# A change to a kernel

A Trainium2 kernel in raw Bass. Each change is traced through the code before it is run; then its result is given, and at the end why.

## The inputs

From the reference program:

~~~python
kernel_name = 'mk_flamingo_gated_d2_seqx_r8_9fe5d6'
~~~

The reference program's inputs, by name, type and shape:

~~~text
x: float32 [16, 64, 256]
ctx_512: float32 [16, 64, 64]
g_xattn: float32 [2]
g_ffn: float32 [2]
L0_xattn_Wq: float32 [2048, 256]
L0_xattn_w_kc_q: float32 [16, 128, 192]
L0_xattn_w_kc_kv: float32 [16, 128, 64]
L0_xattn_W_qr: float32 [16, 192, 64]
L0_xattn_W_kr: float32 [16, 64, 64]
L0_xattn_Wo: float32 [256, 2048]
L0_ffn_router_gate: float32 [8, 256]
L0_ffn_expert_gate_up: float32 [8, 256, 256]
L0_ffn_expert_down: float32 [8, 128, 256]
L1_xattn_Wq: float32 [2048, 256]
L1_xattn_w_kc_q: float32 [16, 128, 192]
L1_xattn_w_kc_kv: float32 [16, 128, 64]
L1_xattn_W_qr: float32 [16, 192, 64]
L1_xattn_W_kr: float32 [16, 64, 64]
L1_xattn_Wo: float32 [256, 2048]
L1_ffn_Wr: float32 [16, 256]
L1_ffn_bias: float32 [16]
L1_ffn_Wg: float32 [16, 256, 128]
L1_ffn_Wu: float32 [16, 256, 128]
L1_ffn_Wd: float32 [16, 128, 256]
L1_ffn_sWg: float32 [256, 128]
L1_ffn_sWu: float32 [256, 128]
L1_ffn_sWd: float32 [128, 256]
~~~

## The kernel

This version passes the check below. Parts that the changes do not touch are left out, as marked.

~~~python
from contextlib import ExitStack
import numpy as np
import concourse.bass as bass
from concourse import mybir
P = 128
NB, S, DM = 16, 64, 256
L, DC = 64, 64
H, K, DQ, R = 16, 128, 192, 64
HP = H // 2
TOK = NB * S
NT = TOK // P
NCH = DM // P
# ... lines 13 to 39 left out
def build(nc, x, kvT, kvTrot, kv, cosT, sinT, cosR, sinR, cosQ, sinQ, attn0, attn1, ffn0, ffn1,
          router0, router1, bias1, gates, ident_d, iota_d, tables, out):
    with ExitStack() as ctx:
        def sb(name, shape, dt=F32):
            return ctx.enter_context(nc.sbuf_tensor(name, shape, dt))
        def split(name, shape):
            return [sb(f"{name}_{part}", shape, F32R) for part in ("hi", "lo")]
        def sem(name):
            return ctx.enter_context(nc.semaphore(name))
        (SQC, SQS, SWF, SWG, SWD, SW, SA, SKBD, SG, SPROBS, SVBD, SPT, SLAB) = columns(
            2 * TOK, 2 * TOK, 2 * PACKF, 4 * GU, 4 * DM, 2 * 2048, 4 * 2 * DQ, NB * 2 * L, TOK, NT * 2 * L,
            2 * NB * 2 * DC, 2 * HP * TOK)
# ... lines 52 to 54 left out
        def split_at(name, shape, word, step):
            return [at_word(f"{name}_{part}", shape, word + k * step, F32R) for k, part in enumerate(("hi", "lo"))]
        X = sb("X", [P, NT, DM])
        xs = split("xs", [P, NCH, TOK])
        ident = sb("ident", [P, P])
        kbd = at_word("kbd", [P, NB, 2 * L], SKBD)
        values = at_word("values", [P, NB, DC], SVBD)
# ... lines 62 to 77 left out
        cosQ_s, sinQ_s = sb("cosQ_s", [P, 3, S]), sb("sinQ_s", [P, 3, S])
# ... lines 79 to 93 left out
        rope_scratch = at_word("rope_scratch", [P, NB, L], SPT + HP * TOK)
        kvT_s, kvTrot_s = probs[:].rearrange("p t a l -> p (t a) l"), rope_scratch[:]
        kv_s = [WF[u][:, 0:HALF].rearrange("p (b l) -> p b l", b=NB // 2) for u in range(2)]
        rope_s = [kvTrot_s[:, u * NB // 2:(u + 1) * NB // 2] for u in range(2)]
# ... lines 98 to 151 left out
        psum = [ctx.enter_context(nc.psum_tensor(f"ps{n}", [P, HALF], F32)) for n in range(8)]
# ... lines 153 to 158 left out
        context_step = sem("context_step")
# ... lines 160 to 170 left out
        class AttnSems:
            def __init__(s, n):
                p = f"at{n}_"
# ... lines 174 to 191 left out
        class FfnSems:
            def __init__(s, n):
                p = f"ff{n}_"
                s.w = [sem(f"{p}w{u}") for u in range(2)]
                s.ghi, s.wg = sem(p + "ghi"), sem(p + "wg")
                s.dhi, s.wd = sem(p + "dhi"), sem(p + "wd")
# ... lines 198 to 228 left out
        CONTEXT_ORDER = [b for k in range(NB // 2) for b in (k, k + NB // 2)]
        def context_bank(b):
            return (2 * (b % 8) + b // 8) % 8
# ... lines 232 to 234 left out
        at = [AttnSems(n) for n in range(2)]
# ... lines 236 to 241 left out
        def _(sp):
            def row(a, n):
                return a[bass.ds(n, 1)].rearrange("a p c -> (a p) c")
            def load_query_part(n, u, src):
                cut = (WO0, WO1)[n]
                sp.dma_start(W[u][:, 0:cut], src[:, 0:cut]).then_inc(at[n].w[u], 16)
            def load_output_part(n, u, src):
                cut, end = ((WO0, PACK0), (WO1, PACK1))[n]
                sp.dma_start(W[u][:, cut:end], src[:, cut:end]).then_inc(at[n].wo[u], 16)
# ... lines 251 to 258 left out
            sp.dma_start(ident[:], ident_d).then_inc(ident_loaded, 16)
# ... lines 260 to 265 left out
            for dst, src in ((kvT_s, kvT.rearrange("p (b l) -> p b l", b=NB)), (cosT_s[:], cosT),
                             (kvTrot_s, kvTrot.rearrange("p (b l) -> p b l", b=NB)), (sinT_s[:], sinT)):
                sp.dma_start(dst, src).then_inc(context_cols_loaded, 16)
            for dst, src in (*((kv_s[u], kv.rearrange("p (h b l) -> h p b l", h=2, b=NB // 2)[u]) for u in range(2)),
# ... lines 270 to 275 left out
            with sp.Fori(0, HP // 2 - 1) as j:
                for u in range(2):
                    sp.wait_ge(at[0].g, 4 * j + 2 * u + 2)
                    load_query_part(0, u, row(attn0, 2 * j + 2 + u))
                    sp.wait_ge(at[0].n, 2 * j + u + 1)
# ... lines 281 to 283 left out
                sp.dma_start(WF[u][:], ffn0[u]).then_inc(ff[0].w[u], 16)
            for u in range(2):
                sp.wait_ge(at[0].n, HP - 1 + u)
                load_pair(1, u, attn1[u])
            sp.wait_ge(zeros_ready, 2)
            spare = NBLK - 2 * TOK // P
            sp.dma_start(y_dram[2 * TOK:NBLK * P].rearrange("(b p) d -> p b d", p=P),
                         no_rows[:].unsqueeze(1).to_broadcast([P, spare, DM])).then_inc(rows_cleared, 16)
            with sp.Fori(0, (EXPERTS[0] - 2) // 2) as j:
                for u in range(2):
                    sp.wait_ge(ff[0].wd, 2 * j + u + 1)
                    sp.dma_start(WF[u][:], row(ffn0, 2 * j + 2 + u)).then_inc(ff[0].w[u], 16)
            def load_experts(k):
                first, end = WGROUPS[k]
                sp.dma_start(WE_raw[:, first:end, 1, :], ffn1[first:end].rearrange("e p c -> p e c")).then_inc(
                    sparse.w[k], 16)
            sp.wait_ge(ff[0].x, NT * EXPERTS[0])
            sp.dma_start(WS_raw[:], ffn1[E1]).then_inc(sparse.ws, 16)
            load_experts(0)
            with sp.Fori(0, HP // 2 - 1) as j:
                for u in range(2):
                    sp.wait_ge(at[1].m, 2 * j + u + 1)
                    load_query_part(1, u, row(attn1, 2 * j + 2 + u))
                    sp.wait_ge(at[1].n, 2 * j + u + 1)
                    load_output_part(1, u, row(attn1, 2 * j + 2 + u))
            sp.wait_ge(at[1].n, HP)
            load_experts(1)
            sp.wait_ge(at[1].t, 2 * HP)
            sp.wait_ge(at[1].s, 2 * HP)
            load_experts(2)
            sp.wait_ge(at[1].c, NB)
            load_experts(3)
            sp.wait_ge(at[1].o, NT // 2)
            load_experts(4)
            sp.wait_ge(at[1].o, NT)
            sp.dma_start(table[:], tables).then_inc(sparse.table, 16)
            xrows = xn_dram.rearrange("(t p) d -> p t d", p=P)
            for g in range(2):
                sp.wait_ge(ln[3].xn, ln[3].before + 2 * g + 2)
                sp.wait_ge(ln[3].xn_act, ln[3].before + 2 * g + 2)
                sp.dma_start(xrows[:, 4 * g:4 * g + 4, :], xn[:, 4 * g:4 * g + 4, :]).then_inc(sparse.xn[g], 16)
            sp.wait_ge(rows_cleared, 16)
            for i in range(NPAIR):
                nb = width(i)
                sp.wait_ge(sparse.by, i + 1)
                sp.dma_start(y_dram[first_of(i) * P:(first_of(i) + nb) * P].rearrange("(b p) d -> p b d", p=P),
                             yout[:, i % YB, 0:nb * DM].rearrange("p (b d) -> p b d", b=nb)).then_inc(
                    sparse.y_out[i % YB], 16)
            ov = out.rearrange("(t p) d -> p t d", p=P)
            for t in range(NT):
                sp.wait_ge(sparse.x, 3 * NT - 2 * (NT - 1 - t))
                sp.dma_start(ov[:, t, :], X[:, t, :]).then_inc(out_written, 16)
            sp.wait_ge(out_written, 16 * NT)
        @block.gpsimd
        def _(pool):
            nc.gpsimd.memset(kbd[:], 0.0).then_inc(zeros_ready, 1)
            nc.gpsimd.memset(no_rows[:], 0.0).then_inc(zeros_ready, 1)
            def for_batches(tbl, count):
                return tbl.unsqueeze(1).to_broadcast([P, count, tbl.shape[1]])
            def step(dst, a, b, op):
                nc.gpsimd.tensor_tensor(dst, a, b, op).then_inc(context_step, 1)
            def rope_cols():
                pool.wait_ge(context_cols_loaded, 16 * 4)
                pool.wait_ge(ln[0].xn, ln[0].before + 4)
                step(kvT_s, kvT_s, for_batches(cosT_s[:], NB), ALU.mult)
                step(kvTrot_s, kvTrot_s, for_batches(sinT_s[:], NB), ALU.mult)
                pool.wait_ge(context_step, 2)
                step(kvT_s, kvT_s, kvTrot_s, ALU.add)
            def rope_rows():
                hd = DC // 2
                pool.wait_ge(context_step, 3)
                pool.wait_ge(context_rows_loaded, 16 * 4)
                for u in range(2):
                    for lo, hi in ((0, hd), (hd, 0)):
                        step(rope_s[u][:, :, lo:lo + hd], kv_s[u][:, :, hi:hi + hd],
                             for_batches(sinR_s[:, lo:lo + hd], NB // 2), ALU.mult)
                pool.wait_ge(context_step, 7)
                for u in range(2):
                    step(kv_s[u], kv_s[u], for_batches(cosR_s[:], NB // 2), ALU.mult)
                for u in range(2):
# ... lines 364 to 370 stand in the diff
                    nc.gpsimd.tensor_copy(kbd[rows, later, new], kbd[rows, later, old]).then_inc(context_step, 1)
                pool.wait_ge(context_step, KEYS_MOVED)
                nc.gpsimd.memset(kbd[0:DC, later, 0:L], 0.0).then_inc(kbd_ready, 1)
                nc.gpsimd.memset(kbd[DC:P, later, L:2 * L], 0.0).then_inc(kbd_ready, 1)
                pool.wait_ge(kbd_ready, 3)
            def turned_queries(i):
                for h in range(2):
                    tk = slice(h * HALF, (h + 1) * HALF)
                    pool.wait_ge(at[0].q_ev, 6 * i + 3 * h + 2)
                    for j in range(2):
                        nc.gpsimd.tensor_tensor(qc[:, j, tk], qc[:, j, tk], qs[:, 1 - j, tk],
                                                ALU.add).then_inc(at[0].turned, 1)
            def normalise(s):
                def pair(i):
                    for h in range(2):
                        pool.wait_ge(s.rec, 2 * i + h + 1)
                        part = probs[:, 4 * h:4 * h + 4]
                        nc.gpsimd.tensor_tensor(
                            part, part, rowrec[:, 4 * h:4 * h + 4, :].unsqueeze(3).to_broadcast([P, 4, 2, L]),
                            ALU.mult).then_inc(s.p, 1)
                if s is at[0]:
                    with pool.Fori(1, HP) as i:
                        turned_queries(i)
                        pair(i - 1)
                    return
                first = WGROUPS[0][1]
                pair(0)
                lower_weights(WS[1][:], WS_raw[:], WS[0][:], 1)
                with pool.Fori(0, first) as e:
                    pair(e + 1)
                    lo, raw, hi = (w[:, bass.ds(e, 1), part, :].rearrange("p a c -> p (a c)")
                                   for w, part in ((WE, 1), (WE_raw, 1), (WE, 0)))
                    lower_weights(lo, raw, hi, e + 2)
                with pool.Fori(first + 1, HP - 1) as i:
                    pair(i)
            def lower_weights(dst, raw, upper, count):
                pool.wait_ge(sparse.whi, count)
                nc.gpsimd.tensor_tensor(dst, raw, upper.bitcast(F32), ALU.subtract).then_inc(sparse.wlo, 1)
            def whole_stream(n, h, dst):
                pool.wait_ge(ln[n].lo, ln[n].before + 2 * h + 2)
                hi, lo = (part[:, :, h * HALF:(h + 1) * HALF].bitcast(F32) for part in xs)
                nc.gpsimd.tensor_tensor(dst[:, :, h * HALF:(h + 1) * HALF], hi, lo, ALU.add).then_inc(ln[n].whole, 1)
            def lower_parts(n):
                s = ff[n]
                def gate_up(e, u):
                    pool.wait_ge(s.ghi, e + 1)
                    nc.gpsimd.tensor_tensor(WG[u][1][:], WF[u][:, 0:GU], WG[u][0][:].bitcast(F32),
                                            ALU.subtract).then_inc(s.wg, 1)
                def down(e, u):
                    pool.wait_ge(s.dhi, e + 1)
                    nc.gpsimd.tensor_tensor(WD[u][1][:], WF[u][:, GU:PACKF], WD[u][0][:].bitcast(F32),
                                            ALU.subtract).then_inc(s.wd, 1)
                def hidden_lower(k, u, h, pair):
                    pool.wait_ge(s.hhi, k + 1)
                    nc.gpsimd.tensor_tensor(hT[u][1][:, h * HALF:(h + 1) * HALF], hid[:, pair, :],
                                            hT[u][0][:, h * HALF:(h + 1) * HALF].bitcast(F32),
                                            ALU.subtract).then_inc(s.h, 1)
                def body(i, u, gu=True, d=True):
                    hidden_lower(2 * i, u, 0, 0)
                    hidden_lower(2 * i + 1, u, 1, 1)
                    if gu:
                        gate_up(i + 2, u)
                    if d:
                        down(i + 1, 1 - u)
# ... lines 435 to 440 stand in the diff
                hidden_lower(1, 1, 0, 1)
                hidden_lower(2, 0, 1, 0)
                gate_up(2, 0)
                gate_up(3, 1)
                hidden_lower(3, 1, 1, 1)
                down(2, 0)
                ne = EXPERTS[n]
                pairs = (ne - 4) // 2
                with pool.Fori(0, pairs) as j:
                    body(2 * j + 2, 0)
                    body(2 * j + 3, 1)
                for i in range(2 * pairs + 2, ne - 1):
                    body(i, i % 2, gu=i + 2 < ne, d=i + 1 < ne)
                hidden_lower(2 * ne - 2, (ne - 1) % 2, 0, 0)
            def sparse_ffn():
                s = sparse
                def expert_lower(e):
                    lower_weights(WE[:, e, 1, :], WE_raw[:, e, 1, :], WE[:, e, 0, :], e + 2)
                def hidden_lower(h):
                    pool.wait_ge(s.hhi, h + 1)
                    cols = slice(h * HALF, (h + 1) * HALF)
                    nc.gpsimd.tensor_tensor(hT1[1][:, cols], hid1[:, h, :], hT1[0][:, cols].bitcast(F32),
                                            ALU.subtract).then_inc(s.h, 1)
                for e in range(WGROUPS[0][1], E1):
                    expert_lower(e)
                hidden_lower(0)
                pool.wait_ge(s.routed_dve, TOKENS)
                for g in range(2):
                    pool.wait_ge(s.xn[g], 16)
                for j in range(NBLK):
                    if j >= XG:
                        pool.wait_ge(s.bt, (j - XG + ODD) // 2 + 1)
                    nc.gpsimd.indirect_dma_start(out=xg[:, j % XG, :], out_offset=None, in_=xn_dram,
                                                 in_offset=bass.IndirectOffsetOnAxis(ap=idx[:, j:j + 1], axis=0)).then_inc(
                        s.got[j % XG], 16)
                pool.wait_ge(s.routed_dve, NEEDED)
                written = [pool.value_load(y_needed[0:1, b:b + 1], min_val=16 * len(range(b, FEWEST, YB)),
                                           max_val=16 * len(range(b, NPAIR, YB))) for b in range(YB)]
                pool.wait_ge(s.y_out[0], 16 * len(range(0, FEWEST, YB)))
                for b in range(YB):
                    pool.wait_ge(s.y_out[b], written[b])
                for t in range(NT):
                    for k in range(2):
                        nc.gpsimd.indirect_dma_start(
                            out=fg[:, k, t, :], out_offset=None, in_=y_dram,
                            in_offset=bass.IndirectOffsetOnAxis(ap=pos[:, k * NT + t:k * NT + t + 1], axis=0)).then_inc(
                            s.back[t], 16)
            rope_cols()
# ... lines 489 to 495 stand in the diff
        @block.tensor
        def _(pe):
            def product(dst, lhs, rhs, start=True, stop=True):
                nc.tensor.matmul(dst, lhs[0], rhs[0], start=start, stop=False)
                nc.tensor.matmul(dst, lhs[0], rhs[1], start=False, stop=False)
                return nc.tensor.matmul(dst, lhs[1], rhs[0], start=False, stop=stop)
            def bridge(count, bank):
                for _ in range(count):
                    nc.tensor.matmul(psum[bank][:, 0:P], ident[:], ident[:], start=True, stop=True)
            def cut(parts, *index):
                return [part[index] for part in parts]
            def transpose_tiles(n, g, banks):
                for b in range(2):
                    for k in range(2):
                        t = 4 * g + 2 * b + k
                        pe.wait_ge((ln[n].xn, ln[n].xn_act)[b], ln[n].before + 2 * g + k + 1)
                        for c in range(NCH):
                            last = nc.tensor.transpose(psum[banks[b]][:, (2 * c + k) * P:(2 * c + k + 1) * P],
                                                       xn[:, t, c * P:(c + 1) * P], ident[:])
                    last.then_inc(ln[n].tp, 1)
            def score_weights(s, w, bank, wqr, wkr, rows):
                sets = (wkr - wqr) // rows
                for c in range(sets):
                    last = nc.tensor.matmul(psum[bank][0:rows, c * P:(c + 1) * P],
                                            w[:, wqr + c * rows:wqr + (c + 1) * rows], w[:, wkr:wkr + P],
                                            start=True, stop=True)
                last.then_inc(s.wp, 1)
            def turned_score_weights(w, bank):
                for k in range(4):
                    for a in range(2):
                        half = slice(a * DC, (a + 1) * DC)
                        last = nc.tensor.matmul(psum[bank][half, k * DC:(k + 1) * DC],
                                                w[half, WQR0 + k * DC:WQR0 + (k + 1) * DC], w[half, WKR0:WKR0 + DC],
                                                start=True, stop=True)
                last.then_inc(at[0].wp, 1)
            def out_weights(s, w, bank, wo, wck, col=0):
                for a in range(2):
                    last = nc.tensor.matmul(psum[bank][a * DC:(a + 1) * DC, col:col + DM],
                                            w[:, wck + a * DC:wck + (a + 1) * DC],
                                            w[:, wo + a * DM:wo + (a + 1) * DM], start=True, stop=True)
                last.then_inc(s.n, 1)
            def scores(s, i):
                for h in range(2):
                    pe.wait_ge(s.g_ev, 2 * i + h + 1)
                    for t in range(4):
                        for b in range(2):
                            tok = (4 * h + t) * P + b * S
                            last = nc.tensor.matmul(psum[6 + h][b * S:(b + 1) * S, t * P:(t + 1) * P],
# ... lines 544 to 551 stand in the diff
                                                   probs[:, 4 * h + t].rearrange("p a l -> p (a l)"), ident[:])
                    last.then_inc(s.t, 1)
            def context(s, k, pairs):
                for b in (k, k + NB // 2):
                    bank, cols = context_bank(b), slice(pairs.start * S, pairs.stop * S)
                    for a in range(2):
                        rows, to = slice(a * L, (a + 1) * L), a if b < NB // 2 else 1 - a
                        last = nc.tensor.matmul(psum[bank][to * DC:(to + 1) * DC, cols], values[rows, b, :],
                                                probs_T[rows, b // 8, pairs, b % 8 * S:(b % 8 + 1) * S],
                                                start=True, stop=True)
# ... lines 562 to 574 stand in the diff
                        pe.wait_ge(s.c_ev, 2 * k - 6)
                    context(s, k, slice(HP - 1, HP) if k < early else slice(0, HP))
                for t in range(NT):
                    if t == NT - 1:
                        transpose_tiles(n, 0, (0, 1))
                    pe.wait_ge(s.c_ev, max(4 * t + 3 if t < NT // 2 else 4 * t - 12, t + 9))
                    for p in range(HP):
                        last = product(psum[t][:, 0:DM], cut(PT, slice(None), t // 4, p, slice(t % 4 * P, (t % 4 + 1) * P)),
                                       cut(N, slice(None), p), start=(p == 0), stop=(p == HP - 1))
                    last.then_inc(s.o, 1)
            def attention0():
                s = at[0]
                def query_weights(w, chunks=range(NCH)):
                    for c in chunks:
                        for a in range(2):
                            latents = psum[c][:, 0:2 * DQ].rearrange("p (j a d) -> p a j d", j=3, a=2)[:, a]
                            last = nc.tensor.matmul(latents, w[:, WQ0 + a * DM + c * P:WQ0 + a * DM + (c + 1) * P],
                                                    w[:, WCQ0 + a * DQ:WCQ0 + (a + 1) * DQ].rearrange(
                                                        "p (j d) -> p j d", j=3), start=True, stop=True)
                        last.then_inc(s.a, 1)
                def query_latents(h, banks=range(3)):
                    for j in banks:
                        for c in range(NCH):
                            last = product(psum[3 * h + j][:, :],
                                           cut(A, slice(None), c, slice(j * P, (j + 1) * P)),
                                           cut(xs, slice(None), c, slice(h * HALF, (h + 1) * HALF)),
                                           start=(c == 0), stop=(c == NCH - 1))
                        last.then_inc(s.q, 1)
                def turned_products(i, steps):
                    for n in steps:
                        part, k = ((qb[:, 0], 2), (qb[:, 1], 3), (qc[:, 0], 0), (qc[:, 1], 1))[n]
                        for h in range(2):
                            for a in range(2):
                                half, to = slice(a * DC, (a + 1) * DC), a ^ h
                                last = nc.tensor.matmul(psum[4 + h][to * DC:(to + 1) * DC, :],
                                                        Wp[half, k * DC:(k + 1) * DC],
                                                        part[half, h * HALF:(h + 1) * HALF],
                                                        start=(n == 0), stop=(n == 3))
                            if n == 3:
                                last.then_inc(s.g, 1)
                def body(i, u, count, first=False, final=False):
                    w = W[u]
                    if first:
                        bridge(4, 4)
                        pe.wait_ge(ln[0].lo, ln[0].before + 2)
                        pe.wait_ge(s.a_ev, 2)
                        query_latents(0, (0, 1))
                        transpose_tiles(0, 1, (6, 7))
                        query_latents(0, (2,))
                        bridge(3, 4)
                        pe.wait_ge(s.wp_ev, 1)
                        pe.wait_ge(s.n_ev, 1)
                        pe.wait_ge(ln[0].lo, ln[0].before + 4)
                    else:
                        pe.wait_ge(s.a_ev, 2 * i + 2)
                        pe.wait_ge(s.wp_ev, i)
                        pe.wait_ge(s.n_ev, i)
                        query_latents(0)
                        pe.wait_ge(s.g_ev, 2 * i)
                    query_latents(1, (0, 1))
                    if not first:
                        pe.wait_ge(s.q_ev, 6 * i + 4)
                    query_latents(1, (2,))
                    if not first:
                        turned_score_weights(w, 3)
                    if not final:
                        if first:
                            pe.wait_ge(s.q_ev, 6 * i + 2)
                        pe.wait_ge(s.w[1 - u], 16 * (count + u))
                        query_weights(W[1 - u], (0,))
                    pe.wait_ge(s.wp_ev, i + 1)
                    pe.wait_ge(s.q_ev, 6 * i + 6)
                    if not final:
                        query_weights(W[1 - u], (1,))
                    turned_products(i, (0, 1))
                    if not first:
                        pe.wait_ge(s.wo[u], 16 * count)
                    pe.wait_ge(s.turned, 4 * i + 4)
                    if not first:
                        out_weights(s, w, 3, WO0, WCK0, DM)
# ... lines 655 to 677 left out
            def attention1():
                s = at[1]
# ... lines 680 to 684 left out
                def body(i, u, count, first=False, final=False):
                    w = W[u]
                    if not final:
                        pe.wait_ge(s.w[1 - u], 16 * (count + u))
# ... lines 689 to 706 left out
                    pe.wait_ge(s.wo[u], 16 * count)
# ... lines 708 to 721 left out
            def t1(w, bank):
# ... lines 723 to 728 left out
                last.then_inc(at[1].t1, 1)
            def m(w, bank):
# ... lines 731 to 735 left out
                last.then_inc(at[1].m, 1)
            def first_query_weights(t):
                s = at[1]
# ... lines 739 to 748 left out
            def experts(n):
# ... lines 750 to 766 left out
                def down(i, u, first=False, meanwhile=None):
                    pe.wait_ge(s.wd, i + 1)
# ... lines 769 to 815 left out
            def sparse_ffn():
# ... lines 817 to 869 left out
                def block_transposes(i):
# ... lines 871 to 875 left out
                    for b in range(width(i)):
                        for c in range(NCH):
                            last = nc.tensor.transpose(psum[6 + i % 2][:, b * DM + c * P:b * DM + (c + 1) * P],
                                                       xg[:, (first_of(i) + b) % XG, c * P:(c + 1) * P], ident[:])
# ... lines 880 to 900 left out
                def hidden_transposes(i):
# ... lines 902 to 904 left out
                    for b in range(width(i)):
                        last = nc.tensor.transpose(psum[5][:, (i % 2) * DM + b * INTER:(i % 2) * DM + (b + 1) * INTER],
                                                   hd[:, i % 2, b * INTER:(b + 1) * INTER], ident[:])
# ... lines 908 to 970 left out
        def _(act):
# ... lines 972 to 978 left out
            def transposed_tiles(n, g, banks):
                for b in range(2):
                    act.wait_ge(ln[n].tp, ln[n].before + 2 * g + b + 1)
                    tk = slice((4 * g + 2 * b) * P, (4 * g + 2 * b + 2) * P)
                    src = psum[banks[b]][:].rearrange("p (c k) -> p c k", c=NCH)
# ... lines 984 to 992 left out
            def transposed(s, i, banks):
                for h in range(2):
                    act.wait_ge(s.t, 2 * i + h + 1)
                    copy(probs_T[:, h, bass.ds(i, 1), :].rearrange("p a t -> p (a t)"),
                         psum[banks[h]][:]).then_inc(s.t_ev, 1)
# ... lines 998 to 1003 left out
            def context(s, meanwhile=None):
                for n, b in enumerate(CONTEXT_ORDER):
                    act.wait_ge(s.c, n + 1)
                    copy(PT[0][:, b // 8, :, b % 8 * S:(b % 8 + 1) * S],
                         psum[context_bank(b)][:].rearrange("p (h s) -> p h s", h=HP)).then_inc(s.c_hi, 1)
                    if meanwhile:
                        meanwhile(n)
            def gate_up_upper(n, e, u, count):
                act.wait_ge(ff[n].w[u], 16 * count)
# ... lines 1013 to 1019 left out
            def attention0():
                s = at[0]
# ... lines 1022 to 1059 left out
            def t1_and_m(i, which, bank=3):
                s = at[1]
# ... lines 1062 to 1067 left out
            def attention1():
                s = at[1]
# ... lines 1070 to 1111 left out
            def experts(n):
# ... lines 1113 to 1141 left out
                def body(i, u, count, gu=True, d=True, last=False):
# ... lines 1143 to 1148 left out
                    elif n == 0:
                        score_weights(at[1], 0, 0, QH)
                    hidden_upper(2 * i + 1, u, 1, 1)
                    if gu:
                        act.wait_ge(s.gu, 4 * i + 4)
                        gate_up_upper(n, i + 2, u, count)
# ... lines 1155 to 1168 left out
            def sparse_ffn():
# ... lines 1170 to 1214 left out
                act.wait_ge(at[1].o, NT // 2)
# ... lines 1216 to 1261 left out
        def _(dve):
# ... lines 1263 to 1265 left out
            def normalise(n, g, arrived=None, lower=None, lower_at=None, meanwhile=None):
# ... lines 1267 to 1279 left out
                count = [first]
                def link(op):
                    count[0] += 1
                    op.then_inc(s.rstd, 1)
                    if meanwhile:
                        meanwhile(count[0] - first - 1)
                    dve.wait_ge(s.rstd, count[0])
# ... lines 1287 to 1290 left out
                for _ in range(3):
# ... lines 1292 to 1296 left out
                assert count[0] + 1 == s.before_rstd + LN_STEPS * (g + 1)
# ... lines 1298 to 1300 left out
            def lower_part(n, g, banks, parts=range(2)):
                for b in parts:
                    dve.wait_ge(ln[n].hi, ln[n].before + 2 * g + b + 1)
                    tk = slice((4 * g + 2 * b) * P, (4 * g + 2 * b + 2) * P)
                    V.tensor_tensor(xs[1][:, :, tk], psum[banks[b]][:].rearrange("p (c k) -> p c k", c=NCH),
                                    xs[0][:, :, tk].bitcast(F32), ALU.subtract).then_inc(ln[n].lo, 1)
            def layer_norm(n, arrived, banks, lower_at=None):
                normalise(n, 0, arrived)
                normalise(n, 1, arrived, lambda: lower_part(n, 0, banks), lower_at)
# ... lines 1310 to 1315 left out
            def context_lower(s):
                for n, b in enumerate(CONTEXT_ORDER):
                    dve.wait_ge(s.c_hi, n + 1)
                    hi, lo = (part[:, b // 8, :, b % 8 * S:(b % 8 + 1) * S] for part in PT)
                    lower(lo, psum[context_bank(b)][:].rearrange("p (h s) -> p h s", h=HP), hi, s.c_ev)
# ... lines 1321 to 1345 left out
            def query_weights_lower(i, chunks=range(NCH)):
                for c in chunks:
                    dve.wait_ge(at[0].a_hi, 2 * i + c + 1)
                    V.tensor_tensor(A[1][:, c, :], psum[c][:, 0:2 * DQ], A[0][:, c, :].bitcast(F32),
                                    ALU.subtract).then_inc(at[0].a_ev, 1)
            def attention0():
                s = at[0]
                def rope(i, n):
# ... lines 1354 to 1356 left out
                    def times(dst, tbl):
                        return V.tensor_tensor(dst.rearrange("p (b s) -> p b s", s=S),
                                               psum[n][:].rearrange("p (b s) -> p b s", s=S),
                                               tbl[:, j, :].unsqueeze(1).to_broadcast([P, HALF // S, S]), ALU.mult)
# ... lines 1361 to 1388 left out
            def m_lower(i, bank=3):
                s = at[1]
# ... lines 1391 to 1393 left out
            def attention1():
                s = at[1]
# ... lines 1396 to 1660 left out
            def first_lower_parts(k):
# ... lines 1662 to 1665 left out
                elif k == 8:
                    out_weights_lower(at[0], 0, 5)
# ... lines 1668 to 1672 left out
            layer_norm(1, lambda t: add_output(at[0], 0, t), (0, 1), lower_at=NT - 1)
# ... lines 1674 to 1696 left out
            layer_norm(3, lambda t: add_output(at[1], 1, t), (0, 1), lower_at=NT - 1)
# ... lines 1698 to 1702 left out
def layouts(a):
# ... lines 1704 to 1711 left out
    kv = np.transpose(ctx, (1, 0, 2)).reshape(L, NB * DC)
# ... lines 1713 to 1719 left out
    sin, cos = rope_tables(S, DQ)
# ... lines 1721 to 1753 left out
    def expert_pack(wg, wu, wd):
        e = wg.shape[0]
        chunk = lambda w: np.transpose(w.reshape(e, NCH, P, INTER), (0, 2, 1, 3)).reshape(e, P, -1)
        return np.concatenate([chunk(wg), chunk(wu), wd], axis=2)
    def routed_pack(wg, wu, wd):
        e = wg.shape[0]
        both = np.stack([w.reshape(e, NCH, P, INTER) for w in (wg, wu)], axis=3)
        return np.concatenate([np.transpose(both, (0, 2, 1, 3, 4)).reshape(e, P, -1), wd], axis=2)
# ... lines 1762 to 1779 left out
def kernel(**inputs):
# ... lines 1781 to 1788 left out
    return r.results[0]["out"].reshape(NB, S, DM)
~~~

## The check

Each version is built for the chip and then run in the instruction-level simulator with its race detector on. The run must end, and the outputs must be finite and agree with the reference within bounds. A version can fail by a data race, a semaphore race, a deadlock, NaN or inf, wrong values, a read of memory that it has not written, or a refusal by the build. The simulator fills memory that was never written with NaN and refuses most reads of bytes that still belong to an earlier tile. The race detector takes semaphore waits and drains, with what follows from them, as order. Queue order serves between TensorE's matmuls and transposes, except in the row-tile case below; on another engine it does not order a compute instruction's write after an earlier compute instruction's read, whatever the distance. It also counts as data races, when nothing orders them, two engines on one PSUM bank and 32-partition quadrant, reads included; two matmuls from different row tiles of one tiling mode into one bank and quadrant; and two Pool instructions in which different Q7 cores both read or both write the same 16 partitions, the cores being counted from each operand's start partition. A wait on an engine's compute instruction covers its earlier compute instructions. Most reads of SBUF or PSUM bytes last written under another tensor's name are refused, padding included.

## Change 1, to the kernel above

~~~diff
--- before.py
+++ after.py
@@ -364,7 +364,7 @@
                     pool.wait_ge(context_step, 8 + u)
                     step(values[:, u * NB // 2:(u + 1) * NB // 2], kv_s[u], rope_s[u], ALU.add)
             def turn_keys():
-                pool.wait_ge(at[0].s, 2 * HP)
+                pool.wait_ge(at[0].c, NB)
                 later = slice(NB // 2, NB)
                 for rows, old, new in ((slice(0, DC), slice(0, L), slice(L, 2 * L)),
                                        (slice(DC, P), slice(L, 2 * L), slice(0, L))):
@@ -435,6 +435,8 @@
                 for e in range(2):
                     gate_up(e, e)
                     down(e, e)
+                pool.wait_ge(s.wd, 2)
+                turn_keys()
                 whole_stream(2 * n + 1, 0, xnT)
                 whole_stream(2 * n + 1, 1, xnT)
                 hidden_lower(0, 0, 0, 0)
@@ -489,7 +491,6 @@
             turned_queries(0)
             rope_rows()
             normalise(at[0])
-            turn_keys()
             lower_parts(0)
             normalise(at[1])
             sparse_ffn()
@@ -544,8 +545,10 @@
                                                     G[:, tok:tok + S], kbd[:, 2 * (4 * h + t) + b, :],
                                                     start=True, stop=True)
                     last.then_inc(s.s, 1)
-            def transposes(s, i, banks):
+            def transposes(s, i, banks, between=None):
                 for h in range(2):
+                    if h and between:
+                        between()
                     pe.wait_ge(s.p, 2 * i + h + 1)
                     for t in range(4):
                         last = nc.tensor.transpose(psum[banks[h]][:, t * P:(t + 1) * P],
@@ -562,13 +565,19 @@
                     if pairs.stop == HP:
                         last.then_inc(s.c, 1)
             def context_and_output(s, n):
+                def keep(count):
+                    for _ in range(count):
+                        nc.tensor.matmul(psum[context_bank(NB // 2 + early - 1)][:, (HP - 1) * S:HP * S], ident[:],
+                                         ident[:, 0:S], start=True, stop=True)
                 early = 3
                 pe.wait_ge(context_step, ROWS_READY)
                 pe.wait_ge(s.t_ev, 2 * HP - 2)
                 pe.wait_ge(s.n_ev, HP)
                 for k in range(early):
                     context(s, k, slice(0, HP - 1))
-                transposes(s, HP - 1, (6, 7))
+                keep(6)
+                transposes(s, HP - 1, (6, 7), lambda: keep(5))
+                keep(4)
                 pe.wait_ge(s.t_ev, 2 * HP)
                 for k in range(NB // 2):
                     if k >= 4:
~~~

### Trace

1. Diff by hunk.
 - `turn_keys`: its first wait changes from `at[0].s, 2 * HP` (16) to `at[0].c, NB` (16). It touches `kbd`, `context_step` and `kbd_ready`.
 - `lower_parts`: after `gate_up(e, e)` and `down(e, e)` for e = 0, 1 it gains `pool.wait_ge(s.wd, 2)` and `turn_keys()`.
 - Pool top level: `turn_keys()` between `normalise(at[0])` and `lower_parts(0)` is removed.
 - PE `transposes`: a new argument `between`, called when h = 1.
 - PE `context_and_output`: `keep(count)` issues ident products into one context bank, cols 448:512, with counts 6, 5 and 4.

2. Can `at[0].c` reach 16? In `context`, `last.then_inc(s.c, 1)` stands inside `for b in (k, k + NB // 2)` and fires when `pairs.stop == HP`. The early calls use `slice(0, HP - 1)`, so stop = 7 and nothing fires. The main loop k = 0..7 ends at stop 8 each time and gives 2 per k: 2, 4, ..., 16. The count is reachable and exact.

3. Does the new wait still protect `kbd` from attention 0's scores? The old wait named the scores' own semaphore. The scores read `kbd[:, 2 * (4 * h + t) + b, :]`. The last score products of attention 0 precede the last context products on PE, and the Trainium skill's TensorE page says MATMULs start and complete in program order. So c = 16 implies that s had reached 16. The context products read `values` and `probs_T`, not `kbd`. The wait is stronger than before.

4. Does moving the call form a cycle? Pool now does `gate_up(0)`, `down(0)`, `gate_up(1)`, `down(1)` and then waits c = 16. Context needs `context_step` at `ROWS_READY`, `t_ev`, `n_ev`, `p`, and `c_ev` from DVE. The Pool part of these (rope rows, turned queries, pairs) all lies earlier in Pool's order. `rope_rows` makes 4 + 2 + 2 steps on top of 3, so `context_step` is 11 before the keys are turned. The two copies of `turn_keys` make 13, so PE's wait on `ROWS_READY` is not a wait on the moved block. The other direction: Pool now needs `ghi` and `dhi` at 2 before the keys are turned. The turned keys serve only attention 1's scores, which follow experts 0. The ACT lines that raise `ghi` and `dhi` are left out; they could form a cycle only by needing turned keys, which nothing printed suggests.

5. What went with the removed place? `normalise(at[0])` runs `Fori(1, HP)`, i = 1..7, so its last `pair(6)` waits `rec` 14. The old `at[0].s` 16 was therefore not implied by it, and `gate_up(0)` is now free of that wait. Can Pool overwrite something a score product still reads? `gate_up` writes `WG[u][1]`, reads `WF`, and waits `ghi`, which follows ACT's upper half and the weight load. In `columns`, `SWG`, `SWD`, `SG`, `SKBD`, `SQC` and `SQS` are separate entries, and the score operands G and `kbd` have their own. The lines that place WG and most of the overlays are left out, so whether another name lies over WG cannot be read. ACT's upper half of the same pair stands under no Pool-side guard of that kind and must be safe by itself. The printed lines show no clash.

6. Are the Pool cores safe around the half-partition operations? `down(1)` works on partitions 0..127, with cores 0..7 on their own 16. The copy on rows 64..127 counts its cores from start partition 64, so core 0 reads partitions 64..79, which core 4 read in `down`. The checker would call that a race if unordered. `s.wd` is raised by `down(0)` and `down(1)` to exactly 2, and `pool.wait_ge(s.wd, 2)` covers all earlier Pool instructions. Inside, the two copies use partitions 0..63 and 64..127, disjoint. The memsets follow `pool.wait_ge(context_step, KEYS_MOVED)`. On the far side `pool.wait_ge(kbd_ready, 3)` closes before `whole_stream`, which spans all partitions again. The added wait covers exactly the place opened by the move.

7. Could `wait_ge(s.wd, 2)` be met by other increments? The printed incrementer is only `down`; the third, `down(2, 0)`, comes later in Pool's own order. SP and PE only wait on it. It is a clean wait.

8. Do attention 1's readers of `kbd` still come after? The wait lines of PE `attention1` are partly left out. If they wait `kbd_ready` 3, the place does not matter. If they lean on a later Pool increment, every `hidden_lower` and both `whole_stream` calls still follow `turn_keys`. Only `wg` and `wd` 1 and 2 moved ahead of it. PE reaches attention 1 after all experts, whose `s.h` waits cover the block. `turn_keys` runs once, since only `lower_parts(0)` is called.

9. `keep` bank. `context_bank(8 + 3 - 1)` = `context_bank(10)` = (2·2 + 1) % 8 = 5; cols are 7·64 = 448 to 512. The output is [128, 64] with `ident[:]` stationary and `ident[:, 0:64]` moving: K = 128, fp32, one bank, legal. `early` is assigned after the `def` but before the first call, so the closure resolves.

10. Is bank 5 free then? The early contexts write: k = 0 banks 0, 1; k = 1 banks 2, 3; k = 2 banks 4, 5, at cols 0:448. Bank 5 was therefore already taken on both partition halves just before `keep(6)`, and PE's later writes inherit the same order after older readers. The next readers are ACT and DVE for b = 10, index 5 in `CONTEXT_ORDER`; DVE waits `s.c_hi` 6, which follows ACT's wait for `s.c` 6. That count fires only after context(2, 7:8), behind every `keep` on PE. ACT reads banks 6 and 7 for the transposes, not 5.

11. Does `keep` spoil data? `start=True` clears the bits of bank 5 but, as the Trainium skill's PSUM page says, not the data. Cols 0:448 are finished single products with no accumulation pending. Cols 448:512 receive identity values, then context(2, 7:8) overwrites them with `start=True` on both halves (to = 1 for a = 0, to = 0 for a = 1). The values come out right.

12. Row tiles: context products are K = 64 with row tiles at 0 and 64; for b = 10 they land in disjoint halves. `keep` is a full 128-row product, a different tiling mode, so the rule on row tiles of one mode is not met. All are TensorE, for which queue order serves.

13. `transposes(..., between)`: with h = 1 the callback runs before the wait for `p` 2i + 2; `t` still rises once per half. Other callers keep `None`. `keep` raises no semaphore, so no count changes, in attention 1 as well.

14. Weighing. The riskiest new accesses are Pool's offset-partition copies right after `down(1)`, closed by `pool.wait_ge(s.wd, 2)`, and the filler writes in bank 5, closed by the full overwrite before `s.c` 6. What remains is the unseen ACT order and overlays. The forecast is that it passes.

Verdict before the run: it passes the check (chance of passing: 86 in 100).

### Result

The version passed the check. It also gave the right result on a Trainium2 chip.

## Why change 1 passed

A near version failed with a data race:

~~~text
RaceCondition: Serialization hazard (Pool instruction with Q7 core 4 reading SBUF partitions 64-79 then Pool instruction with Q7 core 0 reading SBUF partitions 64-79): the earlier instruction is Pool instruction #68 and engine Pool is only synchronized with Pool instructions through #64 when the current instruction issues; two Q7 cores both reading, or both writing, the same 16 SBUF partitions at the same time can corrupt data and hang the Pool engine (seen on trn2 hardware). Make the Pool engine wait for the earlier instruction's completion before it issues the current one.
Earlier instruction:
[cut]
~~~

From that version to this one:

~~~diff
--- before.py
+++ after.py
@@ -436,4 +436,5 @@
                     gate_up(e, e)
                     down(e, e)
+                pool.wait_ge(s.wd, 2)
                 turn_keys()
                 whole_stream(2 * n + 1, 0, xnT)
~~~

The place most easily broken is the seam where `turn_keys()` now follows `down(1, 1)` on Pool. `down` runs from partition 0, so core 4 reads partitions 64-79. The `tensor_copy` on `slice(DC, P)` starts at partition 64, so core 0 reads partitions 64-79.

The near version lacked only `pool.wait_ge(s.wd, 2)`, and its message names exactly that pair of cores. It says Pool instruction #68 was uncovered and that synchronization reached only #64. Four instructions, `gate_up`, `down`, `gate_up`, `down`, stand between the normalising work and `turn_keys()`, so #68 is likely `down(1, 1)`. The wait on `at[0].c` cannot cover them, because attention 0's context does not depend on them.

`wd` reaches 2 only when both `down` calls finish, and the wait covers earlier Pool instructions. `pool.wait_ge(kbd_ready, 3)` then separates the offset memsets from `whole_stream`.

The deciding rule comes from the message and the settled count of cores from the operand's start partition. The Trainium skill's GPSIMD page adds that consecutive Pool instructions are no barrier between cores.

The `keep` products in bank 5 are harmless: columns 448:512 are overwritten with `start=True` before `c` reaches 6.

The trace in hindsight. The forecast was right. Step 6 decided it: it named core 0 against core 4 on partitions 64..79 and closed the pair with the added wait, the same pair that the near version's message reports. Recounted and holding: `c` reaches 16, `context_step` is 11 then 13, `rec` 14, bank 5, columns 448 to 512, index 5 with a wait for 6. Step 4 rested on the left-out ACT lines and on the unprinted value of `ROWS_READY`, step 5 on left-out overlays, and step 8 on attention 1's left-out waits; the pass settles these doubts for the checker, and the chip run gave the right result.

To carry over. When a Pool block with operands starting at a partition other than 0 is moved behind full-height Pool instructions, map cores to partitions from each start, and check that a wait covers the new last neighbour before the block and that another closes the block.
